# A change to a kernel

A Trainium2 kernel in raw Bass. Each change is traced through the code before it is run; then its result is given, and at the end why.

## The inputs

From the reference program:

~~~python
kernel_name = 'mk_recurrent_d1_jaxref_r8_1c6bea'
~~~

The reference program's inputs, by name, type and shape:

~~~text
L0_attn_x: bfloat16 [2, 2048, 256]
L0_attn_W_qkv: bfloat16 [256, 768]
L0_attn_b_qkv: bfloat16 [768]
L0_attn_W_out: bfloat16 [256, 256]
L0_attn_b_out: bfloat16 [256]
L0_ffn_gate_w: float32 [32, 256]
L0_ffn_Wg: float32 [32, 256, 96]
L0_ffn_Wu: float32 [32, 256, 96]
L0_ffn_Wd: float32 [32, 96, 256]
L0_ffn_cWg: float32 [16, 256, 128]
L0_ffn_cWu: float32 [16, 256, 128]
L0_ffn_cWd: float32 [16, 128, 256]
~~~

## The kernel

This version passes the check below. Parts that the changes do not touch are left out, as marked.

~~~python
import concourse.bass as bass
from concourse import mybir
from contextlib import ExitStack
def gated_attention_moe_kernel(
    nc: bass.Bass,
    x: bass.AP,
    w_qkv: bass.AP,
    bias_qk: bass.AP,
    bias_v: bass.AP,
    w_out: bass.AP,
    bias_out: bass.AP,
    gate_wt: bass.AP,
    wg: bass.AP,
    wu: bass.AP,
    wd: bass.AP,
    cwg: bass.AP,
    cwu: bass.AP,
    cwd: bass.AP,
    out: bass.AP,
):
    fp32 = mybir.dt.float32
    bf16 = mybir.dt.bfloat16
    u32 = mybir.dt.uint32
    i32 = mybir.dt.int32
    ALU = mybir.AluOpType
    ACT = mybir.ActivationFunctionType
    AX = mybir.AxisListType
    ds = bass.ds
    P = 128
    TOK, D = x.shape
    NT = TOK // P
    B = 2
    NQ = NT // B
    S = TOK // B
    H, HD = 16, 16
    HG = P // HD
    NG = H // HG
    E, _, IL = wg.shape
    C, _, IS = cwg.shape
    PER_CHUNK = E // C
    K = 4
    KC = D // P
    IT = IL + IS
    SMALL = 0.05
    EPS_BF16 = 1.00135803e-05
    TILES = TOK * K // P + E
    ROWS = (TILES + 2) * P
    PAY = D + 4
    NEG = -1.0e30
    CK = 1024
    V1 = HD + 1
    PAIRS = B * H // 2
    FF = NQ
    BEFORE = 3
    WITH = TILES // FF
    AFTER = PAIRS - BEFORE - WITH
    assert WITH * FF == TILES and FF % 2 == 0 and AFTER > 0
    ACT_UNITS = (5, 7)
    ORDER = list(range(1, NQ, 2)) + list(range(NQ - 2, -1, -2))
    UNITS = [(hh, i) for hh in range(2) for i in ORDER]
    NU = len(UNITS)
    OG = NQ // 2
    def chunks(i):
        n = P * (i + 1)
        return [(a, min(CK, n - a)) for a in range(0, n, CK)]
    first_chunk = [0]
    for _, i in UNITS:
        first_chunk.append(first_chunk[-1] + len(chunks(i)))
    CPS = first_chunk[-1]
    by_act = [n == 1 or i in ACT_UNITS for _, i in UNITS for n in range(len(chunks(i)))]
    BY_ACT = sum(by_act)
    def count(it, per, k):
        return it * per + (per + k)
    sorted_rows = nc.dram_tensor("sorted_rows", [ROWS, PAY], bf16, kind="Internal").ap()
    expert_rows = nc.dram_tensor("expert_rows", [TILES * P, D], fp32, kind="Internal").ap()
    qk_dram = nc.dram_tensor("qk_dram", [B * NG, P, 2 * S], bf16, kind="Internal").ap()
    att_dram = nc.dram_tensor("att_dram", [PAIRS, P, NQ * 2 * HD], bf16, kind="Internal").ap()
    ctx = ExitStack()
    with ctx:
        def sb(name, shape, dt):
            return ctx.enter_context(nc.sbuf_tensor(name, shape, dt))
        def pb(name, shape, dt):
            return ctx.enter_context(nc.psum_tensor(name, shape, dt))
        def sem(name):
            return ctx.enter_context(nc.semaphore(name))
        up_large = sb("up_large", [P, KC, E * 2 * IL], fp32)
        up_small = sb("up_small", [P, KC, C * 2 * IS], fp32)
        down = sb("down", [P, (E + C) * D], fp32)
        down_large = down[:, 0:E * D]
        down_small = down[:, E * D:(E + C) * D]
        work = sb("work", [P, 9 * S], bf16)
        q_head = [work[:, n * S:(n + 1) * S] for n in range(2)]
# ... lines 93 to 101 left out
        EE = NT * E
# ... lines 103 to 105 left out
        LATE = -(-o_x // D)
# ... lines 107 to 112 left out
        hot = [down[:, o_hot + n * EE // 2:o_hot + (n + 1) * EE // 2].bitcast(bf16)
               .rearrange("p (t e) -> p t e", t=NT) for n in range(K)]
        chosen = down[:, o_chosen:o_chosen + EE // 2].bitcast(bf16)
        assert 4 * EE <= NT * D // 2
        o_small = [o_chosen + EE // 2]
        def routed(*shape):
            n = 1
            for m in shape:
                n *= m
            o_small.append(o_small[-1] + n)
            assert o_small[-1] <= (E + C) * D
            return down[:, o_small[-2]:o_small[-1]]
# ... lines 125 to 136 left out
        YC = CK
# ... lines 138 to 146 left out
        later = sb("later", [P, P], bf16)
        ones = sb("ones", [P, P], bf16)
# ... lines 149 to 183 left out
        owner_f = sb("owner_f", [P, 2], fp32)
        owner_i = sb("owner_i", [P, 2], i32)
        owner_row = sb("owner_row", [1, 2 * P], i32)
        slot = sb("slot", [P, K, NT], u32)
        slot_now = sb("slot_now", [P, NT], u32)
# ... lines 189 to 197 left out
        att_sb = sb("att_sb", [P, NQ // 2, 2, 2, HD], bf16)
        ps_s = [pb(f"ps_s{n}", [P, CK], fp32) for n in range(2)]
        ps_t = [pb(f"ps_t{n}", [P, CK], bf16) for n in range(2)]
        ps_o = pb("ps_o", [P, 512], fp32)
# ... lines 202 to 206 left out
        x_loaded, consts_loaded = sem("x_loaded"), sem("consts_loaded")
        up_loaded, down_loaded = sem("up_loaded"), sem("down_loaded")
        zero_filled, consts_made = sem("zero_filled"), sem("consts_made")
        dve_step, act_step, pool_step = sem("dve_step"), sem("act_step"), sem("pool_step")
# ... lines 211 to 213 left out
        logits_done, exp_neg_done = sem("logits_done"), sem("exp_neg_done")
        logits_shifted, exp_done = sem("logits_shifted"), sem("exp_done")
        chosen_ready, ranks_done = sem("chosen_ready"), sem("ranks_done")
        slots_ready, owners_ready, owners_loaded = sem("slots_ready"), sem("owners_ready"), sem("owners_loaded")
        scattered, router_over = sem("scattered"), sem("router_over")
        proj_done, proj_read = sem("proj_done"), sem("proj_read")
        v_rounded, v_biased = sem("v_rounded"), sem("v_biased")
        qk_staged, qk_stored = sem("qk_staged"), [sem("qk_stored0"), sem("qk_stored1")]
        head_loaded = [sem("head_loaded0"), sem("head_loaded1")]
        top_found = sem("top_found")
        scores_done, scores_copied, rounded, max_taken = (
# ... lines 225 to 233 left out
        att_sorted = [sem("att_sorted0"), sem("att_sorted1")]
        att_loaded, over = [sem("att_loaded0"), sem("att_loaded1")], sem("over")
        gathered = sem("gathered")
        x_again = [sem(f"x_again{n}") for n in range(2)]
        out_stored = [sem(f"out_stored{n}") for n in range(2)]
        att_turned, att_copied, s_projected, s_rounded = sem("att_turned"), sem("att_copied"), sem("s_projected"), sem("s_rounded")
        s_biased_done, y_tanh_done, y_silu_done = sem("s_biased_done"), sem("y_tanh_done"), sem("y_silu_done")
        gated_done, res_done = sem("gated_done"), sem("res_done")
        block = ctx.enter_context(nc.Block())
        XG = 4
        CONSTS = 6
        TG = CK // P
        NX = NT * KC // TG
        QB = 512
        NP_V = NT // 2
        MADE = 15
        @block.sync
        def _(sp):
            for n in range(XG):
                t = NT // XG
                sp.dma_start(x_sb[:, n * t:(n + 1) * t, :],
                             x[n * t * P:(n + 1) * t * P, :].rearrange("(t p) d -> p t d", p=P)).then_inc(x_loaded, 16)
            sp.dma_start(gate_sb[:, :].rearrange("p (c e) -> p c e", c=KC),
                         gate_wt.rearrange("(c p) e -> p c e", p=P)).then_inc(consts_loaded, 16)
            sp.dma_start(wqkv_sb[:, :, :], w_qkv.rearrange("(c p) n -> p c n", p=P)).then_inc(consts_loaded, 16)
            sp.dma_start(wout_sb[:, :, :], w_out.rearrange("(c p) n -> p c n", p=P)).then_inc(consts_loaded, 16)
            sp.dma_start(bqk_sb[:, :], bias_qk).then_inc(consts_loaded, 16)
            sp.dma_start(bv_sb[:, :], bias_v).then_inc(consts_loaded, 16)
            sp.dma_start(bo_sb[:, :], bias_out).then_inc(consts_loaded, 16)
            sp.wait_ge(consts_made, 1)
            for n in range(2):
                r = ROWS // 2
                sp.dma_start(sorted_rows[n * r:(n + 1) * r, :].rearrange("(p r) d -> p r d", p=P),
                             zeros[:, :].unsqueeze(1).to_broadcast([P, r // P, PAY])).then_inc(zero_filled, 16)
            for kc in range(KC):
                for dst, pair, n, w in ((up_large, (wg, wu), E, IL), (up_small, (cwg, cwu), C, IS)):
                    for half, src in enumerate(pair):
                        sp.dma_start(dst[:, kc, :].rearrange("p (e h i) -> p e h i", e=n, h=2)[:, :, half, :],
                                     src[:, kc * P:(kc + 1) * P, :].rearrange("e p i -> p e i")).then_inc(up_loaded, 16)
            for n in range(B * NG * 2):
                sp.wait_ge(qk_staged, n + 1)
                sp.dma_start(qk_dram[n // 2, :, (n % 2) * S:(n % 2 + 1) * S], stage[n % 2])\
                  .then_inc(qk_stored[n % 2], 16)
            sp.wait_ge(owners_ready, 1)
            for n in range(2):
                sp.dma_start(owner_row[0:1, n * P:(n + 1) * P], owner_i[:, n:n + 1]).then_inc(owners_loaded, 16)
            for n in range(2):
                sp.wait_ge(qk_stored[n], 16 * B * NG)
            sp.dma_start(down_large[0:IL, LATE * D:E * D].rearrange("p (e d) -> p e d", e=E - LATE),
                         wd[LATE:E, :, :].rearrange("e i d -> i e d")).then_inc(down_loaded, 16)
            sp.dma_start(down_small.rearrange("p (e d) -> p e d", e=C),
                         cwd.rearrange("e i d -> i e d")).then_inc(down_loaded, 16)
            heads = qk_dram.rearrange("x (h r) n -> (x h) r n", r=HD)
            def load_head(it, hh):
                for rows, at_ in ((q_head, 0), (k_head, S)):
                    sp.dma_start(rows[hh][0:HD, :],
                                 heads[ds(it * 2 + hh, 1), :, at_:at_ + S].rearrange("a p n -> (a p) n"))\
                      .then_inc(head_loaded[hh], 16)
            def next_head(it, hh):
                sp.wait_ge(scores_done, count(it, CPS, first_chunk[NQ * (hh + 1)]))
                load_head(it + 1, hh)
            def store_outputs(it):
                sp.wait_ge(o_read, count(it, 4, 4))
                sp.dma_start(att_dram[ds(it, 1), :, :].rearrange("a p n -> (a p) n"),
                             att_sb[:, :, :, :, :].rearrange("p a b c d -> p (a b c d)")).then_inc(att_stored, 16)
            sp.sem_inc(att_stored, 16)
            for hh in range(2):
                load_head(0, hh)
            with sp.Fori(0, BEFORE) as it:
                for hh in range(2):
                    next_head(it, hh)
                store_outputs(it)
            sp.wait_ge(router_over, 1)
            sp.dma_start(down_large[0:IL, 0:LATE * D].rearrange("p (e d) -> p e d", e=LATE),
                         wd[0:LATE, :, :].rearrange("e i d -> i e d")).then_inc(down_loaded, 16)
            for par in range(2):
                sp.sem_inc(rows_stored[par], 16)
                sp.dma_start(rows_in[:, par, :], sorted_rows[par * P:(par + 1) * P, :]).then_inc(rows_loaded[par], 16)
            with sp.Fori(BEFORE, BEFORE + WITH) as it:
                for j in range(FF):
                    t = (it - BEFORE) * FF + j
                    sp.wait_ge(hidden_done, t * 2 + 2)
                    sp.dma_start(rows_in[:, j % 2, :], sorted_rows[ds((t + 2) * P, P), :])\
                      .then_inc(rows_loaded[j % 2], 16)
                    sp.wait_ge(rows_copied_out, t + 1)
                    sp.dma_start(expert_rows[ds(t * P, P), :], rows_out[:, j % 2, :])\
                      .then_inc(rows_stored[j % 2], 16)
                    if j == FF // 2:
                        next_head(it, 0)
                next_head(it, 1)
                store_outputs(it)
            for par in range(2):
                sp.wait_ge(rows_loaded[par], 16 * (TILES // 2 + 1))
                sp.wait_ge(rows_stored[par], 16 * (TILES // 2 + 1))
            sp.sem_inc(over, 1)
            half = PAIRS // B
            def load_outputs(b):
                sp.dma_start(att_all[:, b * half:(b + 1) * half, :],
                             att_dram[b * half:(b + 1) * half, :, :].rearrange("m p n -> p m n"))\
                  .then_inc(att_loaded[b], 16)
            sp.wait_ge(att_stored, 16 * (BEFORE + WITH + 1))
            load_outputs(0)
            with sp.Fori(BEFORE + WITH, PAIRS - 1) as it:
                for hh in range(2):
                    next_head(it, hh)
                store_outputs(it)
            store_outputs(PAIRS - 1)
            sp.wait_ge(att_stored, 16 * (PAIRS + 1))
            load_outputs(1)
            for par in range(2):
                sp.sem_inc(out_stored[par], 16)
            with sp.Fori(0, NT // 4) as w:
                for par in range(2):
                    sp.wait_ge(res_done, w * 2 + par + 1)
                    sp.sem_inc(sp_mark, 1)
                    sp.dma_start(x_in[par].rearrange("p (t d) -> p t d", t=2),
                                 x[ds((w * 2 + par) * 2 * P, 2 * P), :].rearrange("(t p) d -> p t d", p=P))\
                      .then_inc(x_again[par], 16)
                for par in range(2):
                    sp.wait_ge(res_done, w * 2 + par + 3)
                    sp.sem_inc(sp_mark, 1)
                    sp.dma_start(out[ds((w * 2 + par) * 2 * P, 2 * P), :].rearrange("(t p) d -> p t d", p=P),
                                 gated[par].rearrange("p (t d) -> p t d", t=2)).then_inc(out_stored[par], 16)
# ... lines 357 to 359 left out
        def _(pool):
            pool.memset(zeros[:, :], 0.0).then_inc(consts_made, 1)
            for m in (ident, identf, mask):
                pool.memset(m[:, :], 0.0).then_inc(consts_made, 1)
            for m in (later, ones):
                pool.memset(m[:, :], 1.0).then_inc(consts_made, 1)
            pool.memset(work[:, 0:2 * S], 0.0).then_inc(consts_made, 1)
# ... lines 367 to 372 left out
            pool.affine_select(out=mask[:, :], in_=mask[:, :], compare_op=ALU.is_ge, fill=NEG, base=0,
                               pattern=[[-1, P]], channel_multiplier=1).then_inc(consts_made, 1)
            pool.affine_select(out=later[:, :], in_=later[:, :], compare_op=ALU.is_gt, fill=0.0, base=0,
                               pattern=[[1, P]], channel_multiplier=-1).then_inc(consts_made, 1)
            pool.memset(hidden[:, :, :], 0.0).then_inc(consts_made, 1)
# ... lines 378 to 390 left out
            pool.wait_ge(zero_filled, 32)
            with pool.Fori(0, K) as k:
                pool.tensor_copy(slot_now[:, :], slot[:, ds(k, 1), :].rearrange("p a t -> p (a t)")).then_inc(pool_step, 1)
                pool.tensor_copy(pay_f[:, :, D // 2:D // 2 + 2],
                                 pay_w[:, ds(k, 1), :, :].rearrange("p a t w -> p (a t) w")).then_inc(pool_step, 1)
                pool.wait_ge(pool_step, k * 2 + 2)
                pool.sem_inc(pool_mark, 1)
                for t in range(NT):
                    pool.indirect_dma_start(sorted_rows, bass.IndirectOffsetOnAxis(ap=slot_now[:, t:t + 1], axis=0),
                                            pay[:, t, :], None).then_inc(scattered, 16)
                pool.wait_ge(scattered, (k + 1) * (16 * NT))
            pool.sem_inc(router_over, 1)
            pool.wait_ge(over, 1)
            for t in range(NT):
                pool.indirect_dma_start(y_all[:, t, :], None, expert_rows,
                                        bass.IndirectOffsetOnAxis(ap=slot[:, 0, t:t + 1], axis=0)).then_inc(gathered, 16)
            with pool.Fori(1, K) as k:
                pool.wait_ge(gathered, k * (16 * NT))
                pool.sem_inc(pool_mark, 1)
                pool.tensor_copy(slot_now[:, :], slot[:, ds(k, 1), :].rearrange("p a t -> p (a t)")).then_inc(pool_step, 1)
                pool.wait_ge(pool_step, k + 2 * K)
# ... lines 412 to 424 left out
        def _(act):
# ... lines 426 to 432 left out
            act.activation(r_a, ps_s[0][:, :].rearrange("p (t e) -> p t e", t=NT), ACT.Exp, scale=-1.0)\
               .then_inc(exp_neg_done, 1)
            act.wait_ge(logits_shifted, 1)
            act.activation(r_b, r_b, ACT.Exp).then_inc(exp_done, 1)
            for n in range(NP_V):
# ... lines 438 to 456 left out
            def turned_out(t, ring):
                act.wait_ge(hidden_turned, t + 1)
                act.activation(hidden_t[:, :, :], ps_h.rearrange("p (c t) -> p c t", c=2), ACT.Copy)\
                   .then_inc(hidden_copied, 1)
                tokens_out(t + 1)
            def tokens_out(t):
                act.wait_ge(rows_turned, t + 1)
                act.activation(rows_t[:, :, :], ps_ft.rearrange("p (c t) -> p c t", c=KC), ACT.Copy)\
                   .then_inc(rows_copied, 1)
            def tanh_of_gate(t):
                act.wait_ge(up_done, t + 1)
                act.activation(tanh_g[:, :], ps_f[:, 0:IT], ACT.Tanh, scale=0.5).then_inc(tanh_done, 1)
            def result_out(it, j, t):
                act.wait_ge(down_done, t + 1)
                act.wait_ge(rows_stored[j % 2], ((it - BEFORE) * (FF // 2) + j // 2 + 1) * 16)
                act.activation(rows_out[:, j % 2, :], ps_h, ACT.Copy).then_inc(rows_copied_out, 1)
            def attention_step(it, with_rows):
                for u, (hh, i) in enumerate(UNITS):
                    act.wait_ge(pv_done, count(it, NU, u - 1))
                    for n, (a, w) in enumerate(chunks(i)):
                        c = first_chunk[u] + n
                        act.wait_ge(turned, count(it, CPS, c + 1))
                        act.activation(probs_t[u % 2][:, a:a + w], ps_t[c % 2][:, 0:w], ACT.Exp, scale=HD ** -0.5)\
                           .then_inc(exps_done, 1)
                    for n, (a, w) in enumerate(chunks(UNITS[u + 2][1]) if u + 2 < NU else []):
                        c = first_chunk[u + 2] + n
                        if by_act[c]:
                            act.wait_ge(scores_done, count(it, CPS, c + 1))
                            act.activation(score[(u + 2) % 3][:, a:a + w], ps_s[c % 2][:, 0:w], ACT.Copy)\
                               .then_inc(scores_copied, 1)
                    if with_rows:
                        t = (it - BEFORE) * FF + u // 2
                        if u % 2 == 0:
                            tanh_of_gate(t + 1)
                            result_out(it, u // 2, t)
                        else:
                            turned_out(t + 1, u)
# ... lines 494 to 502 left out
            act.wait_ge(o_read, 4 * PAIRS + 4)
            act.wait_ge(pv_done, NU * PAIRS + NU)
            act.wait_ge(att_loaded[0], 16)
            act.activation(att_rows[:, 0:NQ, :].rearrange("p i (m c) -> p m i c", m=PAIRS // B),
# ... lines 507 to 522 left out
        def _(dve):
            steps = [0]
            def step(ins):
                steps[0] += 1
                ins.then_inc(dve_step, 1)
                dve.wait_ge(dve_step, steps[0])
            def group(*ins):
                for i in ins:
                    steps[0] += 1
                    i.then_inc(dve_step, 1)
                dve.wait_ge(dve_step, steps[0])
# ... lines 534 to 568 left out
            dve.tensor_tensor(r_b, logits, row_max[:, :].unsqueeze(2).to_broadcast([P, NT, E]), ALU.subtract)\
               .then_inc(logits_shifted, 1)
            step(dve.tensor_scalar(r_a, r_a, 1.0, None, ALU.add))
            step(dve.reciprocal(r_a, r_a))
# ... lines 573 to 587 left out
            step(dve.tensor_tensor(chosen_g, chosen_g, hot[3], ALU.add))
            dve.tensor_copy(tmp_s[:, 0:1], row_max[:, 0:1]).then_inc(chosen_ready, 1)
            dve.wait_ge(exp_done, 1)
            for k in range(K):
# ... lines 592 to 613 left out
            step(dve.tensor_scalar(pay_w[:, :, :, 1], both_b[:, :, :], 0.5 * SMALL, None, ALU.mult))
            dve.wait_ge(ranks_done, 1)
            ranks = ps_s[0][:, :].rearrange("p (t e) -> p t e", t=NT)
            totals = ps_s[1][:, :].rearrange("p (t e) -> p t e", t=NT)
# ... lines 618 to 637 left out
            step(dve.tensor_scalar(first_row[:, :], first_row[:, :], float(P), None, ALU.mult))
            step(dve.tensor_tensor(dst, src, totals, ALU.subtract))
            step(dve.tensor_tensor(dst, dst, ranks, ALU.add))
            step(dve.tensor_tensor(dst, dst, first_row[:, :].unsqueeze(1).to_broadcast([P, NT, E]), ALU.add))
            for k in range(K):
                step(dve.tensor_tensor(r_a, hot[k], dst, ALU.mult))
                step(dve.tensor_reduce(slot_f[:, k, :], r_a, AX.X, ALU.add))
            dve.tensor_copy(slot[:, :, :], slot_f[:, :, :]).then_inc(slots_ready, 1)
            step(dve.tensor_tensor(owner_cmp[:, :, :], a[:, :].unsqueeze(1).to_broadcast([P, 2, E]),
                                   tile_f[:, :].unsqueeze(2).to_broadcast([P, 2, E]), ALU.is_le))
            step(dve.tensor_reduce(owner_f[:, :], owner_cmp[:, :, :], AX.X, ALU.add))
            dve.tensor_scalar(owner_i[:, :], owner_f[:, :], float(E - 1), None, ALU.min).then_inc(owners_ready, 1)
            dve.sem_inc(rounded, CPS)
            dve.sem_inc(max_taken, NU)
            dve.sem_inc(o_read, 4)
            dve.wait_ge(proj_done, NP_V + B * NG * 2 * (S // QB))
            dve.wait_ge(v_biased, 2 * NP_V)
            def round_chunk(it, u, n):
                a, w = chunks(UNITS[u][1])[n]
                c = first_chunk[u] + n
                if n:
                    dve.wait_ge(rounded, count(it, CPS, c))
                rows = score[u % 3][:, a:a + w]
                if by_act[c]:
                    dve.wait_ge(scores_copied, count(it, BY_ACT, sum(by_act[:c + 1])))
                    src = rows
                else:
                    dve.wait_ge(scores_done, count(it, CPS, c + 1))
                    src = ps_s[c % 2][:, 0:w]
                if n == 0:
                    v = u - 3 if u >= 3 else [NU - 2, NU - 1, NU - 3][u]
                    dve.wait_ge(turned, count(it, CPS, first_chunk[v + 1] - (0 if u >= 3 else CPS)))
                dve.tensor_scalar(rows, src, 1.0, None if n == 0 else top[:, u % 4, 0:1], ALU.mult, ALU.max,
                                  accum_out=top[:, u % 4, n:n + 1]).then_inc(rounded, 1)
            def subtract_max(it, u):
                w = P * (UNITS[u][1] + 1)
                n = len(chunks(UNITS[u][1]))
                dve.wait_ge(rounded, count(it, CPS, first_chunk[u + 1]))
                dve.tensor_scalar(score[u % 3][:, 0:w], score[u % 3][:, 0:w], top[:, u % 4, n - 1:n], None,
                                  ALU.subtract).then_inc(max_taken, 1)
            def divide(it, g):
                dve.wait_ge(pv_done, count(it, NU, (g + 1) * OG))
                if g == 0:
                    dve.wait_ge(att_stored, it * 16 + 16)
                hh, par = g // 2, UNITS[g * OG][1] % 2
                o = ps_o[:, 0:OG * V1].rearrange("p (i v) -> p i v", i=OG)
                dve.reciprocal(inv_sum[:, g % 2, :], o[:, :, HD]).then_inc(inv_done, 1)
                dve.wait_ge(inv_done, it * 4 + g + 1)
                dve.tensor_tensor(att_sb[:, :, par, hh, :], o[:, :, 0:HD],
                                  inv_sum[:, g % 2, :].unsqueeze(2).to_broadcast([P, OG, HD]), ALU.mult)\
                   .then_inc(o_read, 1)
            def hidden_columns(t, ring):
                dve.wait_ge(tanh_done, t + 1)
                dve.scalar_tensor_tensor(silu_g[:, :], tanh_g[:, :], 1.0, ps_f[:, 0:IT], ALU.add, ALU.mult)\
                   .then_inc(silu_done, 1)
                dve.wait_ge(silu_done, t + 1)
                w = rows_in[:, ring, D:PAY].bitcast(fp32)
                dve.scalar_tensor_tensor(hidden[:, 0, 0:IL], silu_g[:, 0:IL], w[:, 0:1], ps_f[:, IT:IT + IL],
                                         ALU.mult, ALU.mult).then_inc(hidden_done, 1)
                dve.scalar_tensor_tensor(hidden[:, 1, 0:IS], silu_g[:, IL:IT], w[:, 1:2], ps_f[:, IT + IL:2 * IT],
                                         ALU.mult, ALU.mult).then_inc(hidden_done, 1)
            def attention_step(it, with_rows):
                round_chunk(it, 0, 0)
                subtract_max(it, 0)
                for u in range(NU):
                    if u + 1 < NU:
                        for n in range(len(chunks(UNITS[u + 1][1]))):
                            round_chunk(it, u + 1, n)
                        subtract_max(it, u + 1)
                    if with_rows and u % 2 == 1:
                        j = u // 2 + 1
                        hidden_columns((it - BEFORE) * FF + j, j % 2)
                    if u and u % OG == 0:
                        divide(it, u // OG - 1)
                divide(it, 3)
            with dve.Fori(0, BEFORE) as it:
                attention_step(it, False)
            hidden_columns(0, 0)
            with dve.Fori(BEFORE, BEFORE + WITH) as it:
                attention_step(it, True)
            with dve.Fori(BEFORE + WITH, PAIRS) as it:
                attention_step(it, False)
            dve.wait_ge(att_loaded[1], 16)
            dve.wait_ge(pv_done, NU * PAIRS + NU)
            dve.tensor_copy(att_rows[:, NQ:NT, :].rearrange("p i (m c) -> p m i c", m=PAIRS // B),
                            att_all[:, PAIRS // B:PAIRS, :].rearrange("p m (i c) -> p m i c", i=NQ))\
               .then_inc(att_sorted[1], 1)
            for n in range(NT * D // YC):
                dve.wait_ge(y_tanh_done, n + 1)
                y = y_flat[:, n * YC:(n + 1) * YC]
                dve.scalar_tensor_tensor(y, y_tanh[n % 2], 1.0, y, ALU.add, ALU.mult).then_inc(y_silu_done, 1)
            dve.wait_ge(y_silu_done, NT * D // YC)
            dve.sem_inc(s_biased_done, 2)
            dve.sem_inc(gated_done, 2)
            with dve.Fori(0, NT // 4) as w:
                for par in range(2):
                    dve.wait_ge(s_rounded, w * 2 + par + 1)
# ... lines 735 to 744 left out
        def _(pe):
            pe.wait_ge(consts_made, MADE)
            pe.wait_ge(consts_loaded, 16 * CONSTS)
            for n in range(NX):
# ... lines 749 to 751 left out
                for kc in range(KC):
                    for i in range(4):
                        mm = pe.transpose(ps_t[n % 2][:, (kc * 4 + i) * P:(kc * 4 + i + 1) * P],
                                          pay[:, 4 * n + i, kc * P:(kc + 1) * P], ident[:, :])
                mm.then_inc(xt_turned, 1)
            pe.wait_ge(split_ready, 1)
            pe.wait_ge(xt_copied, NX)
            for t in range(NT):
                for kc in range(KC):
                    for n in range(3):
                        mm = pe.matmul(ps_s[0][:, t * E:(t + 1) * E], xnt[:, kc, t * P:(t + 1) * P],
                                       gate_split[:, n, kc * E:(kc + 1) * E],
                                       start=(kc == 0 and n == 0), stop=(kc == KC - 1 and n == 2))
            mm.then_inc(logits_done, 1)
            for n in range(NP_V):
                if n >= 2:
                    pe.wait_ge(v_rounded, n - 1)
                for i in range(2):
                    t = 2 * n + i
                    for kc in range(KC):
                        mm = pe.matmul(proj_bank[n % 2][:, i * D:(i + 1) * D], xnt[:, kc, t * P:(t + 1) * P],
                                       wqkv_sb[:, kc, 2 * D:3 * D], start=(kc == 0), stop=(kc == KC - 1))
                mm.then_inc(proj_done, 1)
            for n in range(B * NG * 2):
                b, g, w = n // (2 * NG), (n // 2) % NG, n % 2
                for c in range(S // QB):
                    m = n * (S // QB) + c
                    if m < 2:
                        pe.wait_ge(v_rounded, NP_V - 1 + m)
                    else:
                        pe.wait_ge(proj_read, m - 1)
                    for kc in range(KC):
                        mm = pe.matmul(proj_bank[(NP_V + m) % 2][:, :],
                                       wqkv_sb[:, kc, w * D + g * P:w * D + (g + 1) * P],
                                       xnt[:, kc, b * S + c * QB:b * S + (c + 1) * QB],
                                       start=(kc == 0), stop=(kc == KC - 1))
                    mm.then_inc(proj_done, 1)
            pe.wait_ge(chosen_ready, 1)
            pe.wait_ge(logits_shifted, 1)
            for dst, left in ((ps_s[0], later), (ps_s[1], ones)):
                for n in range(2):
                    mm = pe.matmul(dst[:, n * 512:(n + 1) * 512], left[:, :], chosen[:, n * 512:(n + 1) * 512],
                                   start=True, stop=True)
            mm.then_inc(ranks_done, 1)
            pe.sem_inc(scores_done, CPS)
            pe.sem_inc(turned, CPS)
            pe.sem_inc(pv_done, NU)
            pe.wait_ge(proj_read, B * NG * 2 * (S // QB))
            pe.wait_ge(slots_ready, 1)
            pe.wait_ge(v_biased, 2 * NP_V)
            def scores(it, u, n):
                hh, i = UNITS[u]
                a, w = chunks(i)[n]
                c = first_chunk[u] + n
                if i == ORDER[0] and n == 0:
                    pe.wait_ge(head_loaded[hh], it * 32 + 32)
                if by_act[(c - 2) % CPS]:
                    pe.wait_ge(scores_copied, count(it, BY_ACT, sum(by_act[:c - 1]) if c >= 2 else
                                                    sum(by_act[:CPS + c - 1]) - BY_ACT))
                else:
                    pe.wait_ge(rounded, count(it, CPS, c - 1))
                for s in range(0, w, 512):
                    e = min(512, w - s)
                    last = a + s + e == P * (i + 1)
                    mm = pe.matmul(ps_s[c % 2][:, s:s + e], q_head[hh][:, i * P:(i + 1) * P],
                                   k_head[hh][:, a + s:a + s + e], start=True, stop=True)
                    if last:
                        mm = pe.matmul(ps_s[c % 2][:, s + e - P:s + e], ident[:, :], mask[:, :],
                                       start=False, stop=True, skip_group_check=True)
                mm.then_inc(scores_done, 1)
            def turn(it, u):
                for n, (a, w) in enumerate(chunks(UNITS[u][1])):
                    c = first_chunk[u] + n
                    if n == 0:
                        pe.wait_ge(max_taken, count(it, NU, u + 1))
                    pe.wait_ge(exps_done, count(it, CPS, c - 1))
                    for s in range(0, w, P):
                        mm = pe.transpose(ps_t[c % 2][:, s:s + P], score[u % 3][:, a + s:a + s + P], ident[:, :])
                    mm.then_inc(turned, 1)
            def outputs(it, u):
                hh, i = UNITS[u]
                if u % OG == 0:
                    pe.wait_ge(o_read, count(it, 4, u // OG))
                pe.wait_ge(exps_done, count(it, CPS, first_chunk[u + 1]))
                o = (i // 2) * V1
                for k in range(i + 1):
                    mm = pe.matmul(ps_o[:, o:o + V1], probs_t[u % 2][:, k * P:(k + 1) * P],
                                   values[:, ds(it * (NQ * 2 * V1) + (k * 2 + hh) * V1, V1)],
                                   start=(k == 0), stop=(k == i))
                mm.then_inc(pv_done, 1)
            def load_owner(t):
                e = pe.value_load(owner_row[0:1, ds(t, 1)], min_val=0, max_val=E - 1)
                return e, e // PER_CHUNK
            def turn_tokens(t, ring, loads):
                pe.wait_ge(rows_loaded[ring], loads * 16)
                for kc in range(KC):
                    mm = pe.transpose(ps_ft[:, kc * P:(kc + 1) * P], rows_in[:, ring, kc * P:(kc + 1) * P], ident[:, :])
                mm.then_inc(rows_turned, 1)
            def up(t, owner):
                e, c = owner
                pe.wait_ge(rows_copied, t + 1)
                gu = ps_f[:, 0:2 * IT].rearrange("p (h i) -> p h i", h=2)
                for w, at_, n, off in ((up_large, e, IL, 0), (up_small, c, IS, IL)):
                    for kc in range(KC):
                        mm = pe.matmul(gu[:, :, off:off + n], rows_t[:, kc, :],
                                       w[:, kc, ds(at_ * (2 * n), 2 * n)].rearrange("p (h i) -> p h i", h=2),
                                       start=(kc == 0), stop=(kc == KC - 1))
                mm.then_inc(up_done, 1)
            def turn_hidden(t):
                pe.wait_ge(hidden_done, t * 2 + 2)
                for n in range(2):
                    mm = pe.transpose(ps_h[:, n * P:(n + 1) * P], hidden[:, n, :], identf[:, :])
                mm.then_inc(hidden_turned, 1)
            def down_product(t, owner):
                e, c = owner
                pe.wait_ge(hidden_copied, t + 1)
                pe.matmul(ps_h, hidden_t[0:IL, 0, :], down_large[0:IL, ds(e * D, D)], start=True, stop=False)
                pe.matmul(ps_h, hidden_t[:, 1, :], down_small[:, ds(c * D, D)],
                          start=False, stop=True).then_inc(down_done, 1)
            def attention_step(it, with_rows):
                scores(it, 0, 0)
                scores(it, 1, 0)
                owners = [load_owner((it - BEFORE) * FF + n) for n in range(2)] if with_rows else []
                for u in range(NU):
                    turn(it, u)
                    more = len(chunks(UNITS[u + 2][1])) if u + 2 < NU else 0
                    if more:
                        scores(it, u + 2, 0)
                    t = (it - BEFORE) * FF + u // 2
                    if u:
                        if with_rows:
                            if u % 2 == 1:
                                pe.wait_ge(rows_copied_out, t + 1)
                            else:
                                pe.wait_ge(hidden_copied, t + 1)
                        outputs(it, u - 1)
                    if more > 1:
                        scores(it, u + 2, 1)
                    if with_rows and u % 2 == 0:
                        up(t + 1, owners[1])
                        if u % OG == 0:
                            pe.wait_ge(o_read, count(it, 4, u // OG))
                        down_product(t, owners[0])
                        if u + 2 < NU:
                            owners = [owners[1], load_owner(t + 2)]
                    elif with_rows:
                        turn_hidden(t + 1)
                        turn_tokens(t + 2, (u // 2) % 2, (it - BEFORE) * (FF // 2) + u // 4 + 2)
                if with_rows:
                    pe.wait_ge(hidden_copied, (it - BEFORE) * FF + FF + 1)
                outputs(it, NU - 1)
            with pe.Fori(0, BEFORE) as it:
                attention_step(it, False)
            pe.wait_ge(up_loaded, 16 * 4 * KC)
            pe.wait_ge(down_loaded, 48)
            pe.wait_ge(owners_loaded, 32)
            turn_tokens(0, 0, 1)
            up(0, load_owner(0))
            pe.wait_ge(o_read, count(BEFORE, 4, 0))
            turn_hidden(0)
            turn_tokens(1, 1, 1)
            with pe.Fori(BEFORE, BEFORE + WITH) as it:
                attention_step(it, True)
            with pe.Fori(BEFORE + WITH, PAIRS) as it:
                attention_step(it, False)
            pe.wait_ge(o_read, 4 * PAIRS + 4)
            for b in range(B):
                pe.wait_ge(att_sorted[b], 1)
            with pe.Fori(0, NT // 4) as w:
                for par in range(2):
                    for i in range(2 * KC):
                        mm = pe.transpose(ps_t[par][:, i * P:(i + 1) * P],
                                          att_flat[:, ds((w * 2 + par) * 2 * D + i * P, P)], ident[:, :])
                    mm.then_inc(att_turned, 1)
                for par in range(2):
                    pe.wait_ge(att_copied, w * 2 + par + 1)
                    for i in range(2):
                        for kc in range(KC):
                            mm = pe.matmul(proj_bank[par][:, i * D:(i + 1) * D],
                                           att_t[par][:, (i * KC + kc) * P:(i * KC + kc + 1) * P],
                                           wout_sb[:, kc, :], start=(kc == 0), stop=(kc == KC - 1))
                    mm.then_inc(s_projected, 1)
                pe.wait_ge(s_rounded, w * 2 + 2)
def kernel(L0_attn_x, L0_attn_W_qkv, L0_attn_b_qkv, L0_attn_W_out, L0_attn_b_out, L0_ffn_gate_w,
           L0_ffn_Wg, L0_ffn_Wu, L0_ffn_Wd, L0_ffn_cWg, L0_ffn_cWu, L0_ffn_cWd):
    import numpy as np
    import concourse.bacc as bacc
    from concourse import mybir as mb
    from concourse.bass_utils import run_bass_kernel_spmd as run
    x = np.asarray(L0_attn_x)
    b_qkv, b_out = np.asarray(L0_attn_b_qkv), np.asarray(L0_attn_b_out)
    d = x.shape[2]
    ins = {
# ... lines 945 to 950 left out
        "gate_wt": np.asarray(L0_ffn_gate_w).T,
        "wg": L0_ffn_Wg, "wu": L0_ffn_Wu, "wd": L0_ffn_Wd,
        "cwg": L0_ffn_cWg, "cwu": L0_ffn_cWu, "cwd": L0_ffn_cWd,
    }
    nc = bacc.Bacc("TRN2", target_bir_lowering=False, num_devices=1)
    arrays, args = {}, {}
    for name, a in ins.items():
        a = np.ascontiguousarray(a)
        arrays[f"in_{name}"] = a
        args[name] = nc.dram_tensor(f"in_{name}", a.shape, mb.dt.from_np(a.dtype), kind="ExternalInput").ap()
    out = nc.dram_tensor("out_rows", (x.shape[0] * x.shape[1], d), mb.dt.float32, kind="ExternalOutput").ap()
# ... lines 962 to 965 left out
~~~

## The check

Each version is built for the chip and then run in the instruction-level simulator with its race detector on. The run must end, and the outputs must be finite and agree with the reference within bounds. A version can fail by a data race, a semaphore race, a deadlock, NaN or inf, wrong values, a read of memory that it has not written, or a refusal by the build. The simulator fills memory that was never written with NaN and refuses most reads of bytes that still belong to an earlier tile.

## Change 1, to the kernel above

~~~diff
--- before.py
+++ after.py
@@ -55,7 +55,7 @@
     WITH = TILES // FF
     AFTER = PAIRS - BEFORE - WITH
     assert WITH * FF == TILES and FF % 2 == 0 and AFTER > 0
-    ACT_UNITS = (5, 7)
+    ACT_UNITS = ()
     ORDER = list(range(1, NQ, 2)) + list(range(NQ - 2, -1, -2))
     UNITS = [(hh, i) for hh in range(2) for i in ORDER]
     NU = len(UNITS)
@@ -246,6 +246,7 @@
         NX = NT * KC // TG
         QB = 512
         NP_V = NT // 2
+        RANKS_AT = 4
         MADE = 15
         @block.sync
         def _(sp):
@@ -274,15 +275,8 @@
                 sp.wait_ge(qk_staged, n + 1)
                 sp.dma_start(qk_dram[n // 2, :, (n % 2) * S:(n % 2 + 1) * S], stage[n % 2])\
                   .then_inc(qk_stored[n % 2], 16)
-            sp.wait_ge(owners_ready, 1)
-            for n in range(2):
-                sp.dma_start(owner_row[0:1, n * P:(n + 1) * P], owner_i[:, n:n + 1]).then_inc(owners_loaded, 16)
             for n in range(2):
                 sp.wait_ge(qk_stored[n], 16 * B * NG)
-            sp.dma_start(down_large[0:IL, LATE * D:E * D].rearrange("p (e d) -> p e d", e=E - LATE),
-                         wd[LATE:E, :, :].rearrange("e i d -> i e d")).then_inc(down_loaded, 16)
-            sp.dma_start(down_small.rearrange("p (e d) -> p e d", e=C),
-                         cwd.rearrange("e i d -> i e d")).then_inc(down_loaded, 16)
             heads = qk_dram.rearrange("x (h r) n -> (x h) r n", r=HD)
             def load_head(it, hh):
                 for rows, at_ in ((q_head, 0), (k_head, S)):
@@ -299,7 +293,14 @@
             sp.sem_inc(att_stored, 16)
             for hh in range(2):
                 load_head(0, hh)
-            with sp.Fori(0, BEFORE) as it:
+            sp.wait_ge(owners_ready, 1)
+            for n in range(2):
+                sp.dma_start(owner_row[0:1, n * P:(n + 1) * P], owner_i[:, n:n + 1]).then_inc(owners_loaded, 16)
+            sp.dma_start(down_large[0:IL, LATE * D:E * D].rearrange("p (e d) -> p e d", e=E - LATE),
+                         wd[LATE:E, :, :].rearrange("e i d -> i e d")).then_inc(down_loaded, 16)
+            sp.dma_start(down_small.rearrange("p (e d) -> p e d", e=C),
+                         cwd.rearrange("e i d -> i e d")).then_inc(down_loaded, 16)
+            with sp.Fori(0, BEFORE - 1) as it:
                 for hh in range(2):
                     next_head(it, hh)
                 store_outputs(it)
@@ -309,6 +310,9 @@
             for par in range(2):
                 sp.sem_inc(rows_stored[par], 16)
                 sp.dma_start(rows_in[:, par, :], sorted_rows[par * P:(par + 1) * P, :]).then_inc(rows_loaded[par], 16)
+            for hh in range(2):
+                next_head(BEFORE - 1, hh)
+            store_outputs(BEFORE - 1)
             with sp.Fori(BEFORE, BEFORE + WITH) as it:
                 for j in range(FF):
                     t = (it - BEFORE) * FF + j
@@ -337,6 +341,7 @@
                 for hh in range(2):
                     next_head(it, hh)
                 store_outputs(it)
+            sp.sem_inc(head_loaded[0], 32)
             store_outputs(PAIRS - 1)
             sp.wait_ge(att_stored, 16 * (PAIRS + 1))
             load_outputs(1)
@@ -697,19 +702,19 @@
                 dve.scalar_tensor_tensor(hidden[:, 1, 0:IS], silu_g[:, IL:IT], w[:, 1:2], ps_f[:, IT + IL:2 * IT],
                                          ALU.mult, ALU.mult).then_inc(hidden_done, 1)
             def attention_step(it, with_rows):
-                round_chunk(it, 0, 0)
-                subtract_max(it, 0)
                 for u in range(NU):
-                    if u + 1 < NU:
-                        for n in range(len(chunks(UNITS[u + 1][1]))):
-                            round_chunk(it, u + 1, n)
-                        subtract_max(it, u + 1)
+                    ahead = (it, u + 1) if u + 1 < NU else (it + 1, 0)
+                    for n in range(len(chunks(UNITS[ahead[1]][1]))):
+                        round_chunk(*ahead, n)
+                    subtract_max(*ahead)
                     if with_rows and u % 2 == 1:
                         j = u // 2 + 1
                         hidden_columns((it - BEFORE) * FF + j, j % 2)
                     if u and u % OG == 0:
                         divide(it, u // OG - 1)
                 divide(it, 3)
+            round_chunk(0, 0, 0)
+            subtract_max(0, 0)
             with dve.Fori(0, BEFORE) as it:
                 attention_step(it, False)
             hidden_columns(0, 0)
@@ -773,6 +778,14 @@
                                        wqkv_sb[:, kc, 2 * D:3 * D], start=(kc == 0), stop=(kc == KC - 1))
                 mm.then_inc(proj_done, 1)
             for n in range(B * NG * 2):
+                if n == RANKS_AT:
+                    pe.wait_ge(chosen_ready, 1)
+                    pe.wait_ge(logits_shifted, 1)
+                    for dst, left in ((ps_s[0], later), (ps_s[1], ones)):
+                        for n in range(2):
+                            mm = pe.matmul(dst[:, n * 512:(n + 1) * 512], left[:, :], chosen[:, n * 512:(n + 1) * 512],
+                                           start=True, stop=True)
+                    mm.then_inc(ranks_done, 1)
                 b, g, w = n // (2 * NG), (n // 2) % NG, n % 2
                 for c in range(S // QB):
                     m = n * (S // QB) + c
@@ -786,13 +799,6 @@
                                        xnt[:, kc, b * S + c * QB:b * S + (c + 1) * QB],
                                        start=(kc == 0), stop=(kc == KC - 1))
                     mm.then_inc(proj_done, 1)
-            pe.wait_ge(chosen_ready, 1)
-            pe.wait_ge(logits_shifted, 1)
-            for dst, left in ((ps_s[0], later), (ps_s[1], ones)):
-                for n in range(2):
-                    mm = pe.matmul(dst[:, n * 512:(n + 1) * 512], left[:, :], chosen[:, n * 512:(n + 1) * 512],
-                                   start=True, stop=True)
-            mm.then_inc(ranks_done, 1)
             pe.sem_inc(scores_done, CPS)
             pe.sem_inc(turned, CPS)
             pe.sem_inc(pv_done, NU)
@@ -869,14 +875,12 @@
                 pe.matmul(ps_h, hidden_t[:, 1, :], down_small[:, ds(c * D, D)],
                           start=False, stop=True).then_inc(down_done, 1)
             def attention_step(it, with_rows):
-                scores(it, 0, 0)
-                scores(it, 1, 0)
                 owners = [load_owner((it - BEFORE) * FF + n) for n in range(2)] if with_rows else []
                 for u in range(NU):
                     turn(it, u)
-                    more = len(chunks(UNITS[u + 2][1])) if u + 2 < NU else 0
-                    if more:
-                        scores(it, u + 2, 0)
+                    ahead = (it, u + 2) if u + 2 < NU else (it + 1, u + 2 - NU)
+                    more = len(chunks(UNITS[ahead[1]][1]))
+                    scores(*ahead, 0)
                     t = (it - BEFORE) * FF + u // 2
                     if u:
                         if with_rows:
@@ -886,7 +890,7 @@
                                 pe.wait_ge(hidden_copied, t + 1)
                         outputs(it, u - 1)
                     if more > 1:
-                        scores(it, u + 2, 1)
+                        scores(*ahead, 1)
                     if with_rows and u % 2 == 0:
                         up(t + 1, owners[1])
                         if u % OG == 0:
@@ -900,6 +904,8 @@
                 if with_rows:
                     pe.wait_ge(hidden_copied, (it - BEFORE) * FF + FF + 1)
                 outputs(it, NU - 1)
+            scores(0, 0, 0)
+            scores(0, 1, 0)
             with pe.Fori(0, BEFORE) as it:
                 attention_step(it, False)
             pe.wait_ge(up_loaded, 16 * 4 * KC)
~~~

### Trace

1. The hunks, in the diff's order.
- `ACT_UNITS = ()`: changes `by_act`, `BY_ACT` and every `scores_copied` count.
- `RANKS_AT = 4`: new Python constant.
- SP: the `owner_row`, `down_large[LATE*D:]` and `down_small` loads move after the first `load_head` calls; `head_loaded` and `owners_loaded` are touched.
- SP: the first loop runs `BEFORE - 1` trips, and the peeled trip stands after the `router_over` wait and the `rows_in` loads.
- SP: `sem_inc(head_loaded[0], 32)` before the last `store_outputs`.
- DVE: `round_chunk`/`subtract_max` run one unit ahead across iterations, touching `score`, `top`, `rounded`, `max_taken`.
- PE: the ranks matmuls (`ps_s[0]`, `ps_s[1]`, `ranks_done`) move inside the q/k projection loop.
- PE: `scores` runs two units ahead across iterations.

2. Sizes. `chosen` is read as two 512-column slices, and `ps_s[0]` [P, 1024] is viewed as (t e), so NT·E = 1024. The assertion `WITH * FF == TILES` with TILES = 4·NT + E fits NT = 32, E = 32: TILES = 160, FF = NQ = 16, WITH = 10. H = 16 gives PAIRS = 16, AFTER = 3. S = 2048, S // QB = 4, NG = 2, NP_V = 16, B·NG·2 = 8. NU = 32, OG = 8, and CPS = 2·(8·1 + 8·2) = 48.

3. `ACT_UNITS`. `by_act` is now true only for second chunks. ACT's loop copies `by_act[c]` chunks for units 2 and up; units 0 and 1 have i = 1 and 3, one chunk each, so ACT need never copy them. BY_ACT = 16, and all three engines compute counts from the same list. This agrees.

4. PE scores ahead. At u = 30 the call is `scores(it + 1, 0, 0)`. With c = 0, `by_act[46]` is False (unit 30, i = 2), so it waits `rounded` ≥ (it+1)·48 + 47. The initial `sem_inc(rounded, CPS)` gives 48, so this means chunk 46 of the present trip is rounded. DVE rounds unit 30 in its u = 29 trip, before needing the new scores. Bank `ps_s[0]` is then free. At u = 31, c = 1 waits for chunk 47, rounded in DVE's u = 30. No cycle here.

5. Heads ahead. `scores(it+1, 0, 0)` waits `head_loaded[0]` ≥ (it+1)·32 + 32. SP's `next_head(it, 0)` needs only the first 24 chunks of trip it. In the row loop it comes at j == 8, ahead of the trip's end. For it = 2, SP waits `router_over` first, and Pool's scatter does not wait on attention in the printed lines. For it = 15 the call is `scores(16, 0, 0)`, wanting 544; loads give 16·32 = 512 and the added 32 closes it. SP reaches that increment after `next_head(14, ·)` and `store_outputs(14)`, which do not depend on trip 15's end. No deadlock appears.

6. DVE ahead. `round_chunk(it+1, 0, 0)` has v = 30 and waits `turned` for `first_chunk[31] - CPS` at it + 1, which is unit 30 of trip it turned, the last holder of `score[0]`. PE turns unit 30 before calling `scores(it+1, 0, 0)`, so this is met. Aliases of `work` in the tail are left out and are not judged.

7. SP order of loads. The down weights still stand behind `wait_ge(owners_ready, 1)`, and the first heads behind both `qk_stored` waits. Whether a router view shares `work` with the heads lies in lines left out. Nothing is settled against the change here.

8. Ranks matmuls. Can they overwrite logits still being read? PE waits `chosen_ready` and `logits_shifted`; the DVE router work before `chosen_ready` includes `r_a`, the output of ACT's `exp_neg` read of `ps_s[0]`. The exact wait is in a left-out line. The printed waits are the same as in the former place, so moving them does not remove one.

9. The loop variable. The outer loop is `for n in range(B * NG * 2):`; inside `if n == RANKS_AT:` stands `for n in range(2):`. Python does not scope `n` to the inner loop. What is `n` at `b, g, w = n // (2 * NG), (n // 2) % NG, n % 2`?
- Outer trip 3: n = 3, m = 12..15, waits `proj_read` ≥ 11..14.
- Outer trip 4: the inner loop ends with n = 1. Then b, g, w = 0, 0, 1 and m = 1·4 + c = 4..7.
- Outer trip 5: the iterator restores n = 5, m = 20..23, waits 19..22.
So the fifth block computes k of batch 0, group 0, where q of batch 1, group 0 is due. The total of `proj_done` increments stays 16 + 32 = 48, so no consumer starves.

10. Waits in that trip. `pe.wait_ge(proj_read, m - 1)` asks for 3, 4, 5, 6, where the due values are 15, 16, 17, 18. PE already passed 14 in the previous trip, so all four waits are empty. The destination `proj_bank[(NP_V + m) % 2]` goes 0, 1, 0, 1.
- First group writes bank 0, last used by m = 14; its read is the 15th `proj_read`. PE has only established 14.
- Second group writes bank 1, used by m = 15, whose read is the 16th.
- Third group writes bank 0 again, over the first group's result, which a reader fetches only after `proj_done`.

11. Does something else order them? The `chosen_ready` and `logits_shifted` waits could incidentally cover the reads for m = 14 and 15 only if the reader were DVE and read them earlier; the reader lines are left out. They cannot cover the third and fourth groups: the reader cannot read group one before its `proj_done`, and PE issues groups one to four with no effective wait between. The same `proj_bank` is overwritten while a ScalarE or VectorE read of it is unordered. The Trainium skill's PSUM page says two engines on one bank and quadrant at once is a collision that the hardware does not arbitrate.

12. Forecast. Two faults come from the shadowed `n`. The unordered PE writes to `proj_bank` against the reads of earlier projections hold on every schedule as missing order, and a race detector meets them during the projection phase. The wrong q block for batch 1 would show only in the final comparison. The attention look-ahead closes in the printed lines. The first failure expected is a data race in the projection PSUM banks.

Verdict before the run: it fails with a data race (chance of passing: 3 in 100).

### Result

The version failed with a data race.

~~~text
PsumBankConflict: PSUM bank conflict (core 0): Activation READ(ps_o) and the earlier PE WRITE(ps_o) both use PSUM bank 6, partitions 0-31, and nothing orders them: the earlier instruction is PE instruction #362 and engine Activation is only synchronized with PE instructions through #350.
Prior Instruction I-4827 :  PE Matmult out=[dt.float32@ps_o_set:[[512, 128], [1, 512]]] in=[dt.bfloat16@work_set+13312:[[18432, 128], [1, 512]], dt.bfloat16@wqkv_sb_set+1024:[[1536, 128], [1, 128]]] start_tensor_calc=False stop_tensor_calc=True tile_size=(128, 128) tile_position=(0, 0)  update:S[proj_done]++1
Current Instruction I-1219 : ACT Activation wait:S[proj_done]>=31 out=[dt.bfloat16@work_set+7168:[[18432, 128], [1, 512]]] in=[dt.float32@ps_o_set:[[512, 128], [1, 512]], 0, 1, 0] func=ActivationFunctionType.Copy  update:S[proj_read]++1
~~~

## Trying a fix

Steps 9 to 11 found this. Inner `for n in range(2):` leaves n = 1; Activation's read, waiting `proj_done` >= 31, is for m = 14. Its bank, `ps_o`, is rewritten by PE #362, while Activation knows PE only through #350. The ranks loop needs its own variable.

~~~diff
--- before.py
+++ after.py
@@ -783,6 +783,7 @@
                     pe.wait_ge(logits_shifted, 1)
                     for dst, left in ((ps_s[0], later), (ps_s[1], ones)):
-                        for n in range(2):
-                            mm = pe.matmul(dst[:, n * 512:(n + 1) * 512], left[:, :], chosen[:, n * 512:(n + 1) * 512],
+                        for part in range(2):
+                            mm = pe.matmul(dst[:, part * 512:(part + 1) * 512], left[:, :],
+                                           chosen[:, part * 512:(part + 1) * 512],
                                            start=True, stop=True)
                     mm.then_inc(ranks_done, 1)
~~~

With n still 4, m runs 16 to 19, the waits ask `proj_read` for 15 to 18, and q of batch 1, group 0 is projected. The added 32 on `head_loaded[0]` follows PE's wait for 512 through `pv_done` and `o_read`, so it should not race. Left-out aliases of `work` and `down`, met by the earlier loads or the extra scores in the tail, are the remaining risk. Chance of passing: 80 in 100.

The patched version passed the check.

The pass bears out the rename; the patched version was not run on a chip. It cures the fault: trip 4 again projects q of batch 1, group 0, with `proj_read` thresholds 15 to 18. Nothing of the change is given up and no wait is added. The pass covers the moved loads, the look-ahead and the added 32 on `head_loaded[0]` only together; no run tested those hunks alone. The left-out aliases named in the forecast caused no failure.

## Why change 1 failed

The deciding rule, stated by the message and by the Trainium skill's PSUM page, is that PE and Activation must be ordered when they access one bank and quadrant. Before the change the rank products ran after the projection loop, where that loop's `n` was no longer needed, so each `proj_read` wait kept its due threshold. By that page a chip can raise `PSUM_COLLISION` and return wrong reads. The q block is wrong in any case (not run).

The trace in hindsight. Step 9 decided it by seeing the rebound `n`, and step 10 turned it into waits of 3 to 6 against 14 already met. Counting matmuls from #350 makes the reported pair the third-group write against the m = 14 read. Step 10 listed both accesses but paired that read with the first group. The message settles that the reader of m = 14 is Activation, which step 11 left open; its remark about a DVE reader rested on left-out lines, as did steps 6 to 8 in part. The "only if" in that remark is too narrow: a DVE signal also covers an Activation read if DVE waited, before it signalled, for an increment that Activation makes on the read itself or on a later compute instruction. Step 8 counted only the block's own two waits. In the former place the block also stood behind the `proj_read` waits for 15 to 30, which the move takes away; the patched version passed without them. The patched version lacks the second fault too, the wrong q block of batch 1. Its pass under this check also supports the look-ahead closures of steps 4 to 6.

To carry over. When a block with its own Python loop is moved into another loop, check whether it rebinds the outer index, then recompute every semaphore threshold, bank choice and operand slice derived from that index afterwards.
